# A change to a kernel

A Trainium2 kernel in raw Bass. Each change is traced through the code before it is run; then its result is given, and at the end why.

## The inputs

From the reference program:

~~~python
kernel_name = 'mk_audio_tower_d1_tok_audfeat768_r4_592173'
~~~

The reference program's inputs, by name, type and shape:

~~~text
x: float32 [8, 750, 192]
L0_tok_gamma: float32 [192]
L0_tok_beta: float32 [192]
L0_tok_w: float32 [192]
L0_tok_b: float32 [1]
L0_attn_qkv_w: float32 [576, 192]
L0_attn_qkv_b: float32 [576]
L0_attn_out_w: float32 [192, 192]
L0_attn_out_b: float32 [192]
L0_attn_rel_pos_emb: float32 [33, 16]
L0_ffn_w1: float32 [512, 192, 16]
L0_ffn_w2: float32 [192, 512, 16]
~~~

## The kernel

This version passes the check below. Parts that the changes do not touch are left out, as marked.

~~~python
import concourse.bass as bass
from concourse import mybir
from contextlib import ExitStack
F32 = mybir.dt.float32
F16 = mybir.dt.float16
BF16 = mybir.dt.bfloat16
I32 = mybir.dt.int32
U32 = mybir.dt.uint32
ALU = mybir.AluOpType
ACT = mybir.ActivationFunctionType
AX = mybir.AxisListType
B, N, D = 8, 750, 192
# ... lines 13 to 27 left out
TOK = B * T
UT = 3
UN = 128 * UT
UNITS = -(-TOK // UN)
TOKP = UNITS * UN
KT1 = D * CP // 128
MC = HID // 128
# ... lines 35 to 47 left out
def select_and_prepare(nc, sb, pb, sem, x, gamma, beta, w, bias, w1, w2, scores_dram, sorted_dram,
# ... lines 49 to 116 left out
    TURNS = list(turns())
# ... lines 118 to 127 left out
    first_turn = [next(i for i, t in enumerate(TURNS) if t[0] == p) for p in range(MC + 2)]
    last_turn = [max(i for i, t in enumerate(TURNS) if t[0] == p) for p in range(MC + 2)]
    with nc.Block() as block:
# ... lines 131 to 208 left out
        def _(pe):
            pe.wait_ge(ident_ready, 1)
            for i, (piece, f) in enumerate(TURNS):
                if i == first_turn[piece]:
# ... lines 213 to 330 left out
def attention(nc, sb, pb, sem, qkv_w, qkv_b, out_w, out_b, rel, sorted_dram, parts_dram, skew_dram, h2_dram,
# ... lines 332 to 433 left out
    E_JOBS = [("A", 0), ("A", 1), ("A", 2)] + [("O", i) for i in range(3)]
# ... lines 435 to 585 left out
    def norm_no(b, which):
        if which == 0:
            return 2 * b + 1
        return 2 * B + 1 if isinstance(b, int) and b == B - 1 else 2 * b + 4
# ... lines 590 to 668 left out
    def split_values(dve, chain, b, half, k):
        v = V[:, :, half * HALF:(half + 1) * HALF].rearrange("p j (h d) -> p j h d", d=HD)
        vs = [VS[:, :, half * NH2:(half + 1) * NH2, q * HD:(q + 1) * HD] for q in range(3)]
        if k == 0:
            if not (isinstance(b, int) and b == 0):
# ... lines 674 to 716 left out
    def load_band(sp, b, h):
# ... lines 718 to 720 left out
        if not (isinstance(b, int) and b * STEPS + (h - 1) * NT <= 0):
# ... lines 722 to 728 left out
    def load_tokens(sp, b):
        rows = sorted_dram[bass.ds(b * N, T), :] if not isinstance(b, int) else sorted_dram[b * N:b * N + T, :]
# ... lines 731 to 744 left out
    def store_results(sp, b):
        sp.wait_ge(xn_ready, norm_no(b, 1))
        for t, dram in ((h2, h2_dram), (xn, x2_dram)):
            first = (b + 1) * T
            rows = dram[bass.ds(first, T), :] if not isinstance(b, int) else dram[first:first + T, :]
# ... lines 750 to 774 left out
    with nc.Block() as block:
# ... lines 776 to 877 left out
        def _(act):
# ... lines 879 to 895 left out
            def turn(b, more):
# ... lines 897 to 913 left out
                if not more:
                    for k in range(3):
                        read_job(act, "A", k, jobs_before(b) + 6 + k, b)
# ... lines 917 to 919 left out
        def _(pe):
# ... lines 921 to 929 left out
            def turn(b, more):
                for n in range(STEPS + 2):
                    if n < STEPS:
                        pe_score(pe, b, n)
                    for kind, k, base, of in jobs_of(b, more):
                        if JOB_STEP[kind, k] == n:
                            if (kind, k) == ("A", 0):
# ... lines 937 to 1026 left out
def spline_layers(nc, sb, pb, sem, h2_dram, x2_dram, w2_dram, p2_dram, W1S, w1_unscale, ident, out):
    FN = 4 * UN
    ROUND4 = 1.5 * 2.0 ** 25
    A, BB = "A", "B"
    CH = [A, BB, 0, 1, 2, 3]
# ... lines 1032 to 1056 left out
    y_ready, t_ready, c_ready, d_ready, a_ready = [sem(n) for n in ("y3", "t3", "c3", "d3", "a3")]
    q_ready, sq_ready, q2_ready, p3_ready, q3_ready = [sem(n) for n in ("q3_", "sq3", "q23", "p33", "q33")]
    b_ready, hi_ready, lo_ready = [sem(n) for n in ("b3", "hi3", "lo3")]
    masked, basis_ready, group_used = sem("masked"), sem("basis_ready"), sem("group_used")
    l1_done, hid_ready, l2_done, low_ready, sum_ready, scaled, out_ready = [
        sem(n) for n in ("l1_done", "hid_ready", "l2_done", "low_ready", "sum_ready", "scaled3", "out_ready")]
    x_in, xb_ready, xt_done, xt_ready, h_in, stored = [
        sem(n) for n in ("x3_in", "xb_ready", "xt_done", "xt_ready", "h3_in", "stored")]
    half_ready, par_ready = sem("half_ready"), sem("par_ready")
    w2_in, p2_in, const3, stood = sem("w2_in"), sem("p2_in3"), sem("const3"), sem("stood3")
    def no(u, ch):
        if ch == A:
            return 0 if isinstance(u, int) and u == 0 else 6 * u - 4
        if ch == BB:
            return 1 if isinstance(u, int) and u == 0 else 6 * u - 3
        if isinstance(u, int) and u == UNITS:
            return 6 * u - 4 + ch
        return 6 * u - 2 + ch
    def group0(u, ch):
        if ch == A:
            return 0 if isinstance(u, int) and u == 0 else 22 * u - 16
        if ch == BB:
            return 4 if isinstance(u, int) and u == 0 else 22 * u - 12
        if isinstance(u, int) and u == UNITS:
            return 22 * u - 16 + 4 * ch
        return 22 * u - 10 + 4 * ch
    def groups(ch):
        return 2 if ch == BB else 4
    def slot(ch):
        return {A: 0, BB: 1}[ch] if isinstance(ch, str) else ch % 2
    def settle(eng):
        eng.sem_inc(stood, 1)
    def pe_x(pe, u, part):
        k = 2 * u + part
        if part == 0:
            pe.wait_ge(x_in, 16 * (u + 1))
        else:
            pe.wait_ge(xb_ready, u + 1)
        if not (isinstance(u, int) and k == 0):
            pe.wait_ge(xt_ready, k)
        for i in range(UT):
            src = x2l[:, i, 0:128] if part == 0 else xb[:, i, :, :].rearrange("p d a -> p (d a)")
            last = nc.tensor.transpose(PX[:, i * 128:(i + 1) * 128], src, ident[:, :])
        last.then_inc(xt_done, 1)
    def pe_l1(pe, u, ch):
        if ch == A and not (isinstance(u, int) and u == 0):
            pe.wait_ge(hid_ready, MC * u)
        e = slot(ch)
        for g in range(groups(ch)):
            pe.wait_ge(basis_ready, group0(u, ch) + g + 1)
            for r in range(4):
                k = 4 * g + r
                kt = k if ch == A else CP + k
                for m in range(MC):
                    o = L1[m][:, 0:UN]
                    last_k = ch == BB and k == 7
                    nc.tensor.matmul(o, W1S[:, kt, m, 0, :], E[:, e, 0, k, :], start=(kt == 0), stop=False)
                    nc.tensor.matmul(o, W1S[:, kt, m, 0, :], E[:, e, 1, k, :], start=False, stop=False)
                    last = nc.tensor.matmul(o, W1S[:, kt, m, 1, :], E[:, e, 0, k, :], start=False, stop=last_k)
            last.then_inc(group_used, 1)
        if ch == BB:
            pe.wait_ge(group_used, group0(u, ch) + groups(ch))
            pe.sem_inc(l1_done, 1)
    def pe_l2(pe, u, m):
        if m == 0 and not (isinstance(u, int) and u == 1):
            pe.wait_ge(sum_ready, u - 1)
        for g in range(4):
            pe.wait_ge(basis_ready, group0(u, m) + g + 1)
            for r in range(4):
                k = 4 * g + r
                for i in range(UT):
                    o = 512 * i
                    t = slice(128 * i, 128 * (i + 1))
                    w = W2S[:, m * CP + k, :, :].rearrange("p a n -> p (a n)")
                    last_k = m == MC - 1 and k == CP - 1
                    nc.tensor.matmul(L2[:, o:o + 2 * D], E[:, m % 2, 0, k, t], w, start=(m == 0 and k == 0),
                                     stop=False)
                    last = nc.tensor.matmul(L2[:, o + D:o + 2 * D], E[:, m % 2, 1, k, t], W2S[:, m * CP + k, 0, :],
                                            start=False, stop=last_k)
            last.then_inc(group_used, 1)
# ... lines 1137 to 1144 stand in the diff
        else:
# ... lines 1146 to 1151 stand in the diff
        dve.wait_ge(c_ready, n + 1)
        nc.vector.tensor_tensor(TT[:, :, :], TT[:, :, :], C16[:, slot(ch), :, :], ALU.subtract).then_inc(d_ready, 1)
    def front_2(dve, u, ch):
# ... lines 1155 to 1164 stand in the diff
    def mask(dve, u, ch, g):
        s = slot(ch)
        to = gB[:, g:g + 1] if ch == BB else 4.0 * g
        nc.vector.tensor_scalar(E[:, s, 1, 4 * g:4 * g + 4, :], C16[:, s, :, :], to, None, ALU.is_equal).then_inc(masked, 1)
    def buffer_free(dve, u, ch, g):
        if isinstance(u, int) and u == 0:
            return
        if isinstance(u, int) and u == 1 and isinstance(ch, str):
            before = (0, ch)
        else:
            before = {A: (u - 1, 2), BB: (u - 1, 3), 0: (u, A), 1: (u, BB), 2: (u, 0), 3: (u, 1)}[ch]
            if isinstance(u, int) and u == UNITS and ch in (0, 1):
                before = (u - 1, ch + 2)
        dve.wait_ge(group_used, group0(*before) + (g + 1 if g < groups(before[1]) else 0))
    def expand(dve, u, ch, g):
        s = slot(ch)
        if g == 0:
            dve.wait_ge(lo_ready, no(u, ch) + 1)
            buffer_free(dve, u, ch, 0)
            mask(dve, u, ch, 0)
        dve.wait_ge(masked, group0(u, ch) + g + 1)
        ks = slice(4 * g, 4 * g + 4)
        nc.vector.tensor_tensor(E[:, s, 0, ks, :], E[:, s, 1, ks, :], SH[:, s, :, :], ALU.mult)\
          .then_inc(half_ready, 1)
        if g + 1 < groups(ch):
            buffer_free(dve, u, ch, g + 1)
            mask(dve, u, ch, g + 1)
        dve.wait_ge(half_ready, group0(u, ch) + g + 1)
        nc.vector.tensor_tensor(E[:, s, 1, ks, :], E[:, s, 1, ks, :], SL[:, s, :, :], ALU.mult)\
          .then_inc(basis_ready, 1)
    def hidden(dve, u):
        dve.wait_ge(l1_done, u + 1)
        for m in range(MC):
            nc.vector.tensor_scalar(hid[:, m, :], L1[m][:, 0:UN], w1_unscale[:, m:m + 1], None, ALU.mult)\
              .then_inc(hid_ready, 1)
    def sums(dve, u):
        dve.wait_ge(low_ready, u + 1)
        nc.vector.tensor_tensor(low[:, :, :], l2v[:, :, 0:D], low[:, :, :], ALU.add).then_inc(sum_ready, 1)
    def dve_round(dve, front, back):
        if front:
            front_1(dve, *front)
        if back:
            expand(dve, *back, 0)
        if front:
            front_2(dve, *front)
        if back:
# ... lines 1211 to 1225 stand in the diff
        nc.scalar.activation(P2[:, :, :], TT[:, :, :], ACT.Square, bias=two[:, :], scale=-1.0).then_inc(sq_ready, 1)
        act.wait_ge(q_ready, n + 1)
# ... lines 1228 to 1233 stand in the diff
        act.wait_ge(xt_done, 2 * u + part + 1)
        if not (isinstance(u, int) and u == 0):
            act.wait_ge(y_ready, no(u - 1, A if part == 0 else BB) + 1 if not isinstance(u, int) or u > 1
                        else part + 1)
        nc.scalar.activation(xt[:, part, :], PX[:, 0:UN], ACT.Copy).then_inc(xt_ready, 1)
    def act_low(act, u):
        act.wait_ge(l2_done, u + 1)
        if not (isinstance(u, int) and u == 0):
            act.wait_ge(stored, 16 * 3 * u)
        nc.scalar.activation(low[:, :, :], l2v[:, :, D:2 * D], ACT.Copy).then_inc(low_ready, 1)
    def pool_chunk(pool, u, ch):
        n = no(u, ch)
        pool.wait_ge(q2_ready, n + 1)
        settle(pool)
        nc.gpsimd.tensor_tensor(Q2[:, :, :], Q2[:, :, :], QQ[:, :, :], ALU.mult).then_inc(q3_ready, 1)
        pool.wait_ge(hi_ready, n + 1)
        settle(pool)
        nc.gpsimd.tensor_tensor(SL[:, slot(ch), :, :], Q2[:, :, :], SH[:, slot(ch), :, :], ALU.subtract)\
          .then_inc(lo_ready, 1)
    def pool_x(pool, u):
        pool.wait_ge(x_in, 16 * (u + 1))
        if not (isinstance(u, int) and u == 0):
            pool.wait_ge(xt_done, 2 * u)
        settle(pool)
        nc.gpsimd.tensor_copy(xb[:, :, :, :], x2l[:, :, 128:D].unsqueeze(3).broadcast_to([128, UT, 64, 2]))\
          .then_inc(xb_ready, 1)
    def pool_out(pool, u):
        pool.wait_ge(sum_ready, u + 1)
        settle(pool)
        nc.gpsimd.tensor_tensor(low[:, :, :], low[:, :, :], p2row[:, :].unsqueeze(1).broadcast_to([128, UT, D]),
                                ALU.mult).then_inc(scaled, 1)
        pool.wait_ge(scaled, u + 1)
        pool.wait_ge(h_in, 16 * (u + 1))
        settle(pool)
        nc.gpsimd.tensor_tensor(low[:, :, :], low[:, :, :], h2l[:, :, :], ALU.add).then_inc(out_ready, 1)
    def rows_of(dram, u):
        rows = dram[bass.ds(u * UN, UN), :] if not isinstance(u, int) else dram[u * UN:(u + 1) * UN, :]
        return rows.rearrange("(i p) d -> p i d", p=128)
    def sp_x(sp, u):
        if not (isinstance(u, int) and u == 0):
            sp.wait_ge(xb_ready, u)
            settle(sp)
            sp.wait_ge(xt_done, 2 * u)
        sp.dma_start(x2l[:, :, :], rows_of(x2_dram, u)).then_inc(x_in, 16)
    def sp_h(sp, u):
        if not (isinstance(u, int) and u == 0):
            sp.wait_ge(out_ready, u)
        sp.dma_start(h2l[:, :, :], rows_of(h2_dram, u)).then_inc(h_in, 16)
    out_rows = out.rearrange("b t d -> (b t) d")
    def sp_out(sp, u):
        sp.wait_ge(out_ready, u + 1)
        for i in range(UT):
            n = min(128, TOK - (u * UN + 128 * i)) if isinstance(u, int) else 128
            lo = u * UN + 128 * i
            dst = out_rows[bass.ds(lo, n), :] if not isinstance(u, int) else out_rows[lo:lo + n, :]
            sp.dma_start(dst, low[0:n, i, :]).then_inc(stored, 16)
    def loop_units(eng, turn):
        turn(1)
        with eng.Fori(2, UNITS - 1) as u:
            turn(u)
        turn(UNITS - 1)
    def last_turn(u):
        return isinstance(u, int) and u == UNITS - 1
    def first_turn(u):
        return isinstance(u, int) and u == 1
    with nc.Block() as block:
        @block.sync
        def _(sp):
            sp.dma_start(p2row[:, :], p2_dram.partition_broadcast(128)).then_inc(p2_in, 16)
            sp_x(sp, 0)
            sp_h(sp, 0)
            sp.dma_start(W2S[:, :, :, :], w2_dram).then_inc(w2_in, 16)
            sp_x(sp, 1)
            def turn(u):
                if not last_turn(u):
                    sp_x(sp, u + 1)
                if not first_turn(u):
                    sp_out(sp, u - 2)
                    sp_h(sp, u - 1)
            loop_units(sp, turn)
            sp_out(sp, UNITS - 2)
            sp_h(sp, UNITS - 1)
            sp_out(sp, UNITS - 1)
            sp.wait_ge(stored, 16 * 3 * UNITS)
        @block.gpsimd
        def _(pool):
            for r in range(4):
                nc.gpsimd.memset(rbias[:, r:r + 1], 7.5 - r).then_inc(const3, 1)
            nc.gpsimd.memset(two[:, :], 2.0).then_inc(const3, 1)
            nc.gpsimd.iota(gB[:, :], pattern=[[4, 2]], base=0, channel_multiplier=8,
                           allow_small_or_imprecise_dtypes=True).then_inc(const3, 1)
            pool.wait_ge(p2_in, 16)
            pool_x(pool, 0)
            pool_chunk(pool, 0, A)
            pool_x(pool, 1)
            pool_chunk(pool, 0, BB)
            def turn(u):
                for ch in CH:
                    pool_chunk(pool, u, ch)
                    if ch == 0 and not first_turn(u):
                        pool_out(pool, u - 2)
                    if ch == 0 and not last_turn(u):
                        pool_x(pool, u + 1)
            loop_units(pool, turn)
            for m in range(MC):
                pool_chunk(pool, UNITS, m)
                if m == 1:
                    pool_out(pool, UNITS - 2)
            pool_out(pool, UNITS - 1)
        @block.scalar
        def _(act):
# ... lines 1345 to 1353 stand in the diff
                    act_chunk(act, u, ch)
                    if ch == 0 and not first_turn(u):
                        act_low(act, u - 2)
                    if ch == 1 and not last_turn(u):
                        act_x(act, u + 1, 0)
                    if ch == 3 and not last_turn(u):
                        act_x(act, u + 1, 1)
            loop_units(act, turn)
            for m in range(MC):
                act_chunk(act, UNITS, m)
                if m == 1:
                    act_low(act, UNITS - 2)
            act_low(act, UNITS - 1)
        @block.tensor
# ... lines 1368 to 1375 stand in the diff
            def turn(u):
                pe_l1(pe, u, A)
                pe_l1(pe, u, BB)
                if not last_turn(u):
                    pe_x(pe, u + 1, 0)
                pe_l2(pe, u, 0)
                if not last_turn(u):
                    pe_x(pe, u + 1, 1)
                for m in range(1, MC):
                    pe_l2(pe, u, m)
            loop_units(pe, turn)
            for m in range(MC):
                pe_l2(pe, UNITS, m)
        @block.vector
        def _(dve):
            dve.wait_ge(const3, 6)
            nc.vector.tensor_scalar(par[:, :], gB[:, :], 1.0, None, ALU.mult).then_inc(par_ready, 1)
            dve.wait_ge(par_ready, 1)
            nc.vector.tensor_scalar(par[:, :], par[:, :], 15, None, ALU.bitwise_and).then_inc(par_ready, 1)
# ... lines 1395 to 1416 stand in the diff
            sums(dve, UNITS - 2)
            dve_round(dve, (UNITS, 2), (UNITS, 1))
            dve_round(dve, (UNITS, 3), (UNITS, 2))
            dve_round(dve, None, (UNITS, 3))
            sums(dve, UNITS - 1)
def program(nc, x, gamma, beta, w, bias, qkv_w, qkv_b, out_w, out_b, rel, w1, w2, out):
    scores_dram = nc.dram_tensor("scores_dram", (B, N), F32).ap()
    sorted_dram = nc.dram_tensor("sorted_dram", (B * N, D), F32).ap()
    w2_dram = nc.dram_tensor("w2_dram", (128, MC * CP, 2, D), F16).ap()
    parts_dram = nc.dram_tensor("parts_dram", (3, 3, 2, HALF, T), BF16).ap()
    skew_dram = nc.dram_tensor("skew_dram", (2, 128, NT, SKEW), F32).ap()
    h2_dram = nc.dram_tensor("h2_dram", (T + TOKP, D), F32).ap()
    x2_dram = nc.dram_tensor("x2_dram", (T + TOKP, D), F32).ap()
    p2_dram = nc.dram_tensor("p2_dram", (D,), F32).ap()
    with ExitStack() as whole:
        def keep(name, shape, dt):
            return whole.enter_context(nc.sbuf_tensor(name, shape, dt))
        ident = keep("ident", [128, 128], F32)
        W1S = keep("W1S", [128, KT1, MC, 2, 128], F16)
        w1_unscale = keep("w1_unscale", [128, MC], F32)
        with ExitStack() as ctx:
            sb = lambda name, shape, dt: ctx.enter_context(nc.sbuf_tensor(name, shape, dt))
            pb = lambda name, shape, dt: ctx.enter_context(nc.psum_tensor(name, shape, dt))
            sem = lambda name: ctx.enter_context(nc.semaphore(name))
            W2S = sb("W2S", [128, MC * CP, 2, D], F16)
            select_and_prepare(nc, sb, pb, sem, x, gamma, beta, w, bias, w1, w2, scores_dram, sorted_dram,
                               p2_dram, ident, W1S, W2S, w1_unscale, w2_dram)
        with ExitStack() as ctx:
            sb = lambda name, shape, dt: ctx.enter_context(nc.sbuf_tensor(name, shape, dt))
            pb = lambda name, shape, dt: ctx.enter_context(nc.psum_tensor(name, shape, dt))
            sem = lambda name: ctx.enter_context(nc.semaphore(name))
            attention(nc, sb, pb, sem, qkv_w, qkv_b, out_w, out_b, rel, sorted_dram, parts_dram, skew_dram,
                      h2_dram, x2_dram, ident)
        with ExitStack() as ctx:
            sb = lambda name, shape, dt: ctx.enter_context(nc.sbuf_tensor(name, shape, dt))
            pb = lambda name, shape, dt: ctx.enter_context(nc.psum_tensor(name, shape, dt))
            sem = lambda name: ctx.enter_context(nc.semaphore(name))
            spline_layers(nc, sb, pb, sem, h2_dram[T:, :], x2_dram[T:, :], w2_dram, p2_dram, W1S, w1_unscale, ident, out)
_INS = ['x', 'L0_tok_gamma', 'L0_tok_beta', 'L0_tok_w', 'L0_tok_b', 'L0_attn_qkv_w', 'L0_attn_qkv_b',
        'L0_attn_out_w', 'L0_attn_out_b', 'L0_attn_rel_pos_emb', 'L0_ffn_w1', 'L0_ffn_w2']
_OUTS = [((B, T, D), 'float32')]
def kernel(**inputs):
    import numpy as _np
    import concourse.bacc as _bacc
    from concourse import mybir as _mybir
    from concourse.bass_utils import run_bass_kernel_spmd as _run
    nc = _bacc.Bacc("TRN2", target_bir_lowering=False, num_devices=1)
    arrays, args = {}, []
    for name in _INS:
        a = _np.ascontiguousarray(inputs[name])
        arrays[f"in_{name}_dram"] = a
        args.append(nc.dram_tensor(f"in_{name}_dram", a.shape, _mybir.dt.from_np(a.dtype), kind="ExternalInput").ap())
    for i, (shape, dtype) in enumerate(_OUTS):
        dt = _mybir.dt.from_np(_np.dtype(dtype))
        args.append(nc.dram_tensor(f"out_{i}_dram", shape, dt, kind="ExternalOutput").ap())
    program(nc, *args)
    r = _run(nc, [arrays], core_ids=[0])
    got = tuple(r.results[0][f"out_{i}_dram"] for i in range(len(_OUTS)))
    return got[0]
~~~

## The check

Each version is built for the chip and then run in the instruction-level simulator with its race detector on. The run must end, and the outputs must be finite and agree with the reference within bounds. A version can fail by a data race, a semaphore race, a deadlock, NaN or inf, wrong values, a read of memory that it has not written, or a refusal by the build. The simulator fills memory that was never written with NaN and refuses most reads of bytes that still belong to an earlier tile.

## Change 1, to the kernel above

~~~diff
--- before.py
+++ after.py
@@ -1137,8 +1137,17 @@
         if m == MC - 1:
             pe.wait_ge(group_used, group0(u, m) + 4)
             pe.sem_inc(l2_done, 1)
-    def front_1(dve, u, ch):
-        n = no(u, ch)
+    def after(u, ch):
+        if ch == A:
+            return u, BB
+        if ch == BB:
+            return (1, A) if isinstance(u, int) and u == 0 else (u, 0)
+        if ch < MC - 1:
+            return u, ch + 1
+        if isinstance(u, int) and u >= UNITS - 1:
+            return (UNITS, 0) if u == UNITS - 1 else None
+        return u + 1, A
+    def clamp(dve, u, ch):
         if isinstance(ch, str):
             dve.wait_ge(xt_ready, 2 * u + (1 if ch == A else 2))
             src = xt[:, 0 if ch == A else 1, :]
@@ -1146,6 +1155,8 @@
             dve.wait_ge(hid_ready, MC * (u - 1) + ch + 1)
             src = hid[:, ch, :]
         nc.vector.tensor_scalar(Y[:, :], src, 8.0, -8.0, ALU.min, ALU.max).then_inc(y_ready, 1)
+    def front_1(dve, u, ch):
+        n = no(u, ch)
         dve.wait_ge(t_ready, n + 1)
         nc.vector.tensor_scalar(C16[:, slot(ch), :, :], TT[:, :, :], ROUND4, -ROUND4, ALU.add, ALU.add)\
           .then_inc(c_ready, 1)
@@ -1155,10 +1166,11 @@
         dve.wait_ge(a_ready, no(u, ch) + 1)
         nc.vector.tensor_scalar(QQ[:, :, :], TT[:, :, :], 1.0, -1.0, ALU.min, ALU.add).then_inc(q_ready, 1)
     def front_3(dve, u, ch):
-        n = no(u, ch)
-        dve.wait_ge(sq_ready, n + 1)
+        dve.wait_ge(sq_ready, no(u, ch) + 1)
         nc.vector.scalar_tensor_tensor(P2[:, :, :], TT[:, :, :], 2.0, P2[:, :, :], ALU.subtract, ALU.mult)\
           .then_inc(p3_ready, 1)
+    def front_4(dve, u, ch):
+        n = no(u, ch)
         dve.wait_ge(p3_ready, n + 1)
         dve.wait_ge(q3_ready, n + 1)
         nc.vector.tensor_tensor(Q2[:, :, :], Q2[:, :, :], P2[:, :, :], ALU.subtract).then_inc(b_ready, 1)
@@ -1211,15 +1223,24 @@
             expand(dve, *back, 1)
         if front:
             front_3(dve, *front)
-        if back:
-            for g in range(2, groups(back[1])):
-                expand(dve, *back, g)
-    def act_chunk(act, u, ch):
+            if after(*front):
+                clamp(dve, *after(*front))
+        if back and groups(back[1]) == 4:
+            expand(dve, *back, 2)
+        if front:
+            front_4(dve, *front)
+        if back and groups(back[1]) == 4:
+            expand(dve, *back, 3)
+    def act_shift(act, u, ch):
         n = no(u, ch)
         act.wait_ge(y_ready, n + 1)
+        if not (isinstance(u, int) and n == 0):
+            act.wait_ge(p3_ready, n)
         for r in range(4):
             ins = nc.scalar.activation(TT[:, r, :], Y[:, :], ACT.Identity, bias=rbias[:, r:r + 1], scale=INV_H)
         ins.then_inc(t_ready, 1)
+    def act_chunk(act, u, ch):
+        n = no(u, ch)
         act.wait_ge(d_ready, n + 1)
         nc.scalar.activation(TT[:, :, :], TT[:, :, :], ACT.Abs).then_inc(a_ready, 1)
         act.wait_ge(a_ready, n + 1)
@@ -1228,6 +1249,8 @@
         if not (isinstance(u, int) and n == 0):
             act.wait_ge(lo_ready, n)
         nc.scalar.activation(Q2[:, :, :], QQ[:, :, :], ACT.Square, scale=2.0).then_inc(q2_ready, 1)
+        if after(u, ch):
+            act_shift(act, *after(u, ch))
         act.wait_ge(b_ready, n + 1)
         nc.scalar.activation(SH[:, slot(ch), :, :], Q2[:, :, :], ACT.Copy).then_inc(hi_ready, 1)
     def act_x(act, u, part):
@@ -1345,9 +1368,10 @@
             act.wait_ge(const3, 6)
             act_x(act, 0, 0)
             act_x(act, 0, 1)
+            act_shift(act, 0, A)
             act_chunk(act, 0, A)
+            act_x(act, 1, 0)
             act_chunk(act, 0, BB)
-            act_x(act, 1, 0)
             act_x(act, 1, 1)
             def turn(u):
                 for ch in CH:
@@ -1368,8 +1392,8 @@
         def _(pe):
             pe_x(pe, 0, 0)
             pe_x(pe, 0, 1)
+            pe_x(pe, 1, 0)
             pe_l1(pe, 0, A)
-            pe_x(pe, 1, 0)
             pe_x(pe, 1, 1)
             pe_l1(pe, 0, BB)
             pe.wait_ge(w2_in, 16)
@@ -1395,22 +1419,23 @@
             dve.wait_ge(par_ready, 2)
             nc.vector.tensor_copy(gB[:, :], par[:, :]).then_inc(par_ready, 1)
             dve.wait_ge(par_ready, 3)
+            clamp(dve, 0, A)
             dve_round(dve, (0, A), None)
             dve_round(dve, (0, BB), (0, A))
             def turn(u):
                 if first_turn(u):
                     dve_round(dve, (u, A), (0, BB))
+                    hidden(dve, 0)
                 else:
                     dve_round(dve, (u, A), (u - 1, 3))
                 dve_round(dve, (u, BB), (u, A))
-                if first_turn(u):
-                    hidden(dve, 0)
                 dve_round(dve, (u, 0), (u, BB))
                 if not first_turn(u):
                     sums(dve, u - 2)
                 for m in range(1, MC):
+                    if m == MC - 1:
+                        hidden(dve, u)
                     dve_round(dve, (u, m), (u, m - 1))
-                hidden(dve, u)
             loop_units(dve, turn)
             dve_round(dve, (UNITS, 0), (UNITS - 1, 3))
             dve_round(dve, (UNITS, 1), (UNITS, 0))
~~~

### Trace

**Step 1. The diff, hunk by hunk.**
- Hunk 1: adds `after(u, ch)`, which names the next chunk, and starts `clamp` (xt or hid into Y, y_ready).
- Hunk 2: ends `clamp`; `front_1` keeps the rounding (TT, C16).
- Hunk 3: splits `front_3` (P2, p3_ready) from `front_4` (Q2, b_ready).
- Hunk 4: `dve_round` clamps the next chunk after `front_3` and puts `front_4` between expand groups 2 and 3. `act_shift` (Y into TT, t_ready) leaves `act_chunk` and gains a p3_ready wait.
- Hunk 5: `act_chunk` shifts the next chunk before its b_ready wait.
- Hunk 6: ACT prologue: `act_shift(0,A)` added, `act_x(1,0)` before chunk (0,BB).
- Hunk 7: PE prologue: `pe_x(1,0)` before `pe_l1(0,A)`.
- Hunk 8: DVE: `clamp(0,A)` first, `hidden(0)` one round earlier, `hidden(u)` before round (u,3).

**Step 2. `after` against `no`.** Numbers: (0,A)=0, (0,BB)=1, (1,A)=2, (1,BB)=3, (1,0)=4 up to (1,3)=7, (2,A)=8. `after` gives (0,BB), (1,A), (1,BB), (1,0)..., then `u + 1, A`, which numbers 6*2-4=8. At the end (UNITS-1,3) is 6*UNITS-5 and `after` gives (UNITS,0) = 6*UNITS-4. (UNITS,3) gives None, and both callers test for it. For a loop register u, `isinstance` is false, so (u+1,A) is returned; the last loop trip hands on UNITS-1, as wanted. Expressions of u+1 already exist in `act_x(act, u + 1, 0)`. Every chunk is clamped and shifted once, in number order.

**Step 3. Y.** Does `clamp(n+1)` overwrite Y while ACT still reads chunk n? In round n it follows `front_1(n)`, which did `dve.wait_ge(t_ready, n + 1)`; the increment sits on the last of four ACT reads, and the ScalarE queue is strict FIFO per the Trainium skill's PSUM page. Y is free. The shift waits `y_ready, n + 1` for its own chunk.

**Step 4. TT.** The shift of n+1 rewrites TT inside chunk n. Readers of the old TT:
- DVE `front_2(n)`: ACT has passed `act.wait_ge(q_ready, n + 1)`.
- ACT Square into P2: `front_3(n)` waited for its sq_ready, and the shift waits p3_ready n+1 (its own number being n+1).
- DVE `front_3(n)`: the same p3_ready wait.

The DVE subtract into TT for n+1 comes after t_ready n+2. Nothing remains unordered.

**Step 5. P2, QQ and Q2.** `front_4(n)` reads P2 after the shift may have run, but the shift does not write P2. The next P2 write on ACT is in chunk n+1, behind `b_ready, n + 1`. QQ is rewritten by `front_2(n+1)`; Pool's read of QQ is covered by q3_ready in `front_4(n)`, and ACT's read by q2_ready before it. Q2 is rewritten after `lo_ready, n`. `front_4` keeps both its p3_ready and q3_ready waits, so its same-engine read of P2 is semaphored.

**Step 6. SH, SL, C16 and E.** Slots alternate 0,1 with chunk number. SH slot n%2 is written after b_ready n+1, from `front_4(n)` in round n; the old readers on DVE are expands of n-2, all finished in round n-1 on the in-order DVE, and Pool's old read of it for SL is covered by ACT's wait `lo_ready, n`. Group 3 of the back chunk now follows `front_4`, but it uses the opposite slot. C16 for n+1 is written in round n+1, after the masks of n-1 in round n. BB has two groups: groups 0 and 1 run, 2 and 3 are skipped, as `groups(BB)` requires. Group order and counts of masked, half_ready and basis_ready are unchanged.

**Step 7. hid.** Does `hidden(u)` overwrite hid before chunk (u,3) reads it? `clamp(u,3)` is in round (u,2); `hidden(u)` follows that round. The first reader of new data is `clamp(u+1,0)` in round (u+1,BB), waiting MC*u+1. At the end `clamp(UNITS,0)` sits in round (UNITS-1,3) and waits MC*(UNITS-1)+1; that hidden now precedes the round, which is why it moved. For u=1, `clamp(1,0)` is in round (1,BB), and `hidden(0)` stands just before it. Its l1_done 1 needs expand(0,BB), done in round (1,A).

**Step 8. L1 in PSUM.** `hidden(u)` waits l1_done u+1. PE issues that after group_used covers `pe_l1(u,BB)`, whose expands finish in round (u,0), earlier than `hidden(u)`. PE rewrites L1 only after `hid_ready, MC * u`. The allocation of L1, L2 and PX is left out; `hidden` already ran beside `pe_l2` writes.

**Step 9. Prologue, for a cycle.**
- ACT: act_x(0,0), act_x(0,1) give xt_ready 2; shift 0 needs y_ready 1 from `clamp(0,A)`.
- Round (0,A): `clamp(0,BB)` needs xt_ready 2; ACT's shift gets y_ready 2 and p3_ready 1; `front_4` releases chunk 0.
- PE: pe_x(1,0) needs x_in 32 and xt_ready 2. SP's second load needs xb_ready 1 and xt_done 2. Both arrive without l1.
- ACT: act_x(1,0) needs xt_done 3 and y_ready 1, giving xt_ready 3.
- Round (0,BB): `clamp(1,A)` needs xt_ready 3: present before chunk (0,BB). With the old order it would have hung; both moves cure that.
- PE: l1(0,A) uses expands of round (0,BB); pe_x(1,1) needs xb_ready 2 (Pool, after chunk (0,A)) and xt_ready 3. ACT then does act_x(1,1) before chunk (1,A), so `clamp(1,BB)` sees xt_ready 4.

**Step 10. Middle trip, u.** PE's pe_x(u+1,0) follows l1(u,BB), fed by round (u,0). ACT does act_x(u+1,0) after chunk (u,1), early enough for `clamp(u+1,A)` in round (u,3), which needs 2(u+1)+1. pe_x(u+1,1) follows l2(u,0), fed by round (u,1); act_x(u+1,1) follows chunk (u,3), whose shift needs only part 0. `clamp(u+1,BB)` comes in the next round. Is xt overwritten early? `act_x(u+1,0)` waits y_ready no(u,A)+1, the clamp of its old contents; part 1 likewise with BB.

**Step 11. Sums and buffer waits.** `act_low(u-2)` follows chunk (u,0), whose shift needs `clamp(u,1)` in round (u,0); `sums(u-2)` follows that round. l2_done u-1 needs expand(u-1,3), done in round (u,A). Expand (u,2) in round (u,3) waits on l2(u,0), which needs sum_ready u-1, already issued, and expand (u,0), done in round (u,1). Expand (u,3) in round (u+1,A) waits on l2(u,1), behind pe_x(u+1,1), needing xt_ready 2(u+1)+1. No cycle.

**Step 12. Tail.** Rounds (UNITS,0..3) clamp up to (UNITS,3), then None. The last round has no front and expands all four groups. ACT's last chunk shifts nothing. No new operand shape or engine appears; all moved instructions keep theirs.

**Step 13. Weighing.** No fault is found. The riskiest new access is ACT's rewrite of TT for the next chunk in mid-chunk; `act.wait_ge(p3_ready, n)` closes it. The riskiest new wait is `clamp(1,A)` on xt_ready 3, met by the moved `pe_x(pe, 1, 0)` and `act_x(act, 1, 0)`. The same arithmetic on the same data should keep the values. The version is expected to pass.

Verdict before the run: it passes the check (chance of passing: 90 in 100).

### Result

The version passed the check.

## Why change 1 passed

A near version deadlocked:

~~~text
DeadlockException: Deadlock detected!
simulate(): machine quiescent with 44 timeline(s) still parked — deadlock:
  core 0 I-11120: parked on SemWait { wait: SyncWait { sync_type: semaphore, id: 193, ant_name: Some("xt_ready"), wait_mode: sem_ge_imm, wait_value: Some(3), wait_reg: None }, receive_overhead_ns: 7 }
  core 0 I-7430: parked on SemWait { wait: SyncWait { sync_type: semaphore, id: 192, ant_name: Some("xt_done"), wait_mode: sem_ge_imm, wait_value: Some(4), wait_reg: None }, receive_overhead_ns: 0 }
[cut]
~~~

From that version to this one:

~~~diff
--- before.py
+++ after.py
@@ -1371,6 +1371,6 @@
             act_shift(act, 0, A)
             act_chunk(act, 0, A)
+            act_x(act, 1, 0)
             act_chunk(act, 0, BB)
-            act_x(act, 1, 0)
             act_x(act, 1, 1)
             def turn(u):
@@ -1393,6 +1393,6 @@
             pe_x(pe, 0, 0)
             pe_x(pe, 0, 1)
+            pe_x(pe, 1, 0)
             pe_l1(pe, 0, A)
-            pe_x(pe, 1, 0)
             pe_x(pe, 1, 1)
             pe_l1(pe, 0, BB)
@@ -1434,6 +1434,7 @@
                     sums(dve, u - 2)
                 for m in range(1, MC):
+                    if m == MC - 1:
+                        hidden(dve, u)
                     dve_round(dve, (u, m), (u, m - 1))
-                hidden(dve, u)
             loop_units(dve, turn)
             dve_round(dve, (UNITS, 0), (UNITS - 1, 3))
~~~

The change lets DVE clamp the next chunk inside the current round, so the next chunk's xt or hid must exist one round earlier. The tightest place is round (0,BB). There `clamp(1,A)` waits for xt_ready 3, which only `act_x(act, 1, 0)` supplies. In the passing version that call precedes `act_chunk(act, 0, BB)`, and its transpose `pe_x(pe, 1, 0)` precedes `pe_l1(pe, 0, A)`.

The near version had both later. ACT, inside chunk (0,BB), reached `act_shift(1,A)` and waited for y_ready 3. That comes from `clamp(1,A)`, which waited for xt_ready 3, still behind ACT's chunk. PE closed a second cycle: `pe_l1(0,A)` needs groups 2 and 3 of expand(0,A), issued after the clamp.

The message shows a wait on xt_ready 3. It names no engine, but the code leaves only DVE's `clamp(1,A)`: `pe_x(1,1)` waits for the same value, yet PE stops earlier, in `pe_l1(0,A)`. The xt_done 4 wait is then `sp_x(2)`: ACT stops before `act_x(1,1)`, and Pool stops before `pool_x(2)`, at hi_ready 2 in chunk (0,BB).

The `hidden` move prevents a later hang, not run alone: `clamp(UNITS,0)` in round (UNITS-1,3) needs `hidden(UNITS-1)` first. The deciding rule comes from the code: each engine's stream stops at its `wait_ge`, so no increment may sit behind a wait that depends on it.

On a chip. No chip run of this version is shown, and a pass in the simulator leaves that open.

The trace in hindsight. The forecast was right. Step 9 decided it: it followed xt_ready 3 through ACT, PE and DVE and said the old order would have hung, which the near version's run bears out. Step 7 gave the reason for the `hidden` move, and its counts hold: `clamp(UNITS,0)` waits for MC*(UNITS-1)+1. Step 8 rested partly on left-out lines, the allocation of L1, L2 and PX; the pass settles that doubt for the simulator only. The pass also settles, there, the TT and Q2 reuse of steps 4 and 5.

To carry over. When a stage of the next chunk is pulled into the current round, recheck for the prologue, a middle trip and the last trip that every producer it waits on is issued before the pulled stage itself on that stage's engine, and on each other engine before any instruction that waits on the pulled stage or on work behind it.
